# A change to a kernel

A Trainium2 kernel in raw Bass for eight cores. Each change is traced through the code before it is run; then its result is given, and at the end why.

## The inputs

From the reference program:

~~~python
kernel_name = 'mk_prb_d1_jaxref_r8_ec6bf3'
_drawn_inputs = setup_inputs
def setup_inputs(seed: int=0):
    np.random.seed(seed)
    _w = jnp.asarray
    def _L0_attn_setup():
        import jax, jax.numpy as jnp
        import numpy as np
        import math
        EMB = 128
        HEADS = 16
        B, S = (2, 256)
        key = jax.random.key(seed)
        k_x, k_wq, k_bq, k_wu, k_bu = jax.random.split(key, 5)
        lim = 1.0 / math.sqrt(EMB)
        x = jax.random.normal(k_x, (B, S, EMB), dtype=jnp.float32)
        wq = jax.random.uniform(k_wq, (EMB, EMB), jnp.float32, -lim, lim)
        bq = jax.random.uniform(k_bq, (EMB,), jnp.float32, -lim, lim)
        wu = jax.random.uniform(k_wu, (EMB, EMB), jnp.float32, -lim, lim)
        bu = jax.random.uniform(k_bu, (EMB,), jnp.float32, -lim, lim)
        return {'x': x, 'wq': wq, 'bq': bq, 'wu': wu, 'bu': bu}
    _L0_attn_in = _L0_attn_setup()
    def _L0_ffn_setup():
        import jax, jax.numpy as jnp
        import numpy as np
        D_IN, D_HID = (128, 512)
        def _ternary(key, shape):
            return jax.random.randint(key, shape, -1, 2).astype(jnp.float32)
        def _tlin(x, w, s):
            return jnp.einsum('bsi,oi->bso', x, w) * s
        key = jax.random.key(seed)
        ks = jax.random.split(key, 12)
        inv = lambda fan: 1.0 / np.sqrt(fan).astype(np.float32)
        return {'x': jax.random.normal(ks[0], (4, 256, D_IN), dtype=jnp.float32), 'w1_w': _ternary(ks[1], (D_HID, D_IN)), 'w1_s': jax.random.uniform(ks[2], (D_HID,), dtype=jnp.float32) * inv(D_IN), 'w2_w': _ternary(ks[3], (D_HID, D_IN)), 'w2_s': jax.random.uniform(ks[4], (D_HID,), dtype=jnp.float32) * inv(D_IN), 'h1_w': _ternary(ks[5], (D_HID, D_HID)), 'h1_s': jax.random.uniform(ks[6], (D_HID,), dtype=jnp.float32) * inv(D_HID), 'h2_w': _ternary(ks[7], (D_HID, D_HID)), 'h2_s': jax.random.uniform(ks[8], (D_HID,), dtype=jnp.float32) * inv(D_HID), 'w3_w': _ternary(ks[9], (D_IN, D_HID)), 'w3_s': jax.random.uniform(ks[10], (D_IN,), dtype=jnp.float32) * inv(D_HID)}
    _L0_ffn_in = _L0_ffn_setup()
    _d = {'L0_attn_x': _L0_attn_in['x'], 'L0_attn_wq': _L0_attn_in['wq'], 'L0_attn_bq': _L0_attn_in['bq'], 'L0_attn_wu': _L0_attn_in['wu'], 'L0_attn_bu': _L0_attn_in['bu'], 'L0_ffn_w1_w': _L0_ffn_in['w1_w'], 'L0_ffn_w1_s': _L0_ffn_in['w1_s'], 'L0_ffn_w2_w': _L0_ffn_in['w2_w'], 'L0_ffn_w2_s': _L0_ffn_in['w2_s'], 'L0_ffn_h1_w': _L0_ffn_in['h1_w'], 'L0_ffn_h1_s': _L0_ffn_in['h1_s'], 'L0_ffn_h2_w': _L0_ffn_in['h2_w'], 'L0_ffn_h2_s': _L0_ffn_in['h2_s'], 'L0_ffn_w3_w': _L0_ffn_in['w3_w'], 'L0_ffn_w3_s': _L0_ffn_in['w3_s']}
    _x0 = _d['L0_attn_x']
    _d['L0_attn_x'] = jax.random.normal(jax.random.fold_in(jax.random.key(seed), 1), (32, 256, 128), dtype=_x0.dtype)
    del _x0
    return _d
def setup_inputs(seed=0):
    import zlib
    import numpy as np
    out = dict(_drawn_inputs(seed))
    spreads = {}
    factors = {}
    for name, (base, spread) in spreads.items():
        noise = np.random.default_rng([zlib.crc32(name.encode()), seed]).standard_normal(out[name].shape)
        drawn = base * np.exp(spread * noise) if base else spread * noise
        out[name] = jnp.asarray(drawn.astype(out[name].dtype))
    for name, factor in factors.items():
        out[name] = (out[name] * factor).astype(out[name].dtype)
    return out
~~~

## The kernel

This version passes the check below. Parts that the changes do not touch are left out, as marked.

~~~python
from contextlib import ExitStack
import numpy as np
import concourse.bass as bass
from concourse import mybir
from concourse.alu_op_type import AluOpType as ALU
F32 = mybir.dt.float32
F32R = mybir.dt.float32r
I32 = mybir.dt.int32
I16 = mybir.dt.int16
ACT = mybir.ActivationFunctionType
AX = mybir.AxisListType
CORES = 8
BATCH, SEQ, EMB, HID = 32, 256, 128, 512
TOKENS = BATCH * SEQ // CORES
P = 128
HEADS = 16
HD = EMB // HEADS
NJ = EMB // HD
POS = SEQ
BLOCK_TOK = SEQ // NJ
EPS = 1e-5
SCORE_SCALE = 1.0 / float(np.sqrt(EMB))
TT = 512
TILES = TOKENS // TT
SUB = TT // P
SUBS = TOKENS // P
KB = HID // P
QUAD = 32
QUADS = P // QUAD
HALVES = QUAD // BLOCK_TOK
# ... lines 31 to 36 stand in the diff
W3 = H2 + KB * HID
WCOLS = W3 + KB * P
SECTIONS = (UP, H1), (H1, H2), (H2, W3), (W3, WCOLS)
LOADS = (UP, UP + 2 * P), (UP + 2 * P, UP + 4 * P), (UP + 4 * P, H1), (H1, H2), (H2, W3), (W3, WCOLS)
UP_LOAD = 0, 1, 2, 2
SCALES, BIAS_U = 0, 4 * KB + 1
IDENT = BIAS_U + 1
SMALL_A = IDENT + P
# ... lines 45 to 52 stand in the diff
UP_SLOTS = 3
SCORE_SLOTS = 3
WARM_UPS = 12
RING = 4
STORES = (0, 2), (2, 4), (4, 6), (6, 7), (7, 8)
def fast(nc, io, mem, sem, general):
    bank = mem["bank"]
    x_nat, xn_nat, xn_hi, xn_lo, xn_full = mem["rows"][:, 0], mem["rows"][:, 1], mem["xn_hi"], mem["xn_lo"], mem["xn_full"]
# ... lines 61 to 67 stand in the diff
    y_sum, scales = mem["y_sum"], mem["scales"]
    hidden_in = (up_hi, up_lo), (mid_hi, mid_lo)
    hidden_out = (mid_hi, mid_lo), (up_hi, up_lo)
# ... lines 71 to 77 stand in the diff
        return bank[:, 2 * (k % UP_SLOTS):2 * (k % UP_SLOTS) + 2]
    def hidden_bank(n):
        return bank[:, (4 + n) % 6]
    def score_slot(i):
        first = 2 * ((i + 1) % SCORE_SLOTS)
# ... lines 83 to 90 stand in the diff
        if s >= SUBS - 3:
            return bank[:, s - (SUBS - 3), 0:P]
        return sub_bank(s)[:, 2 * P:3 * P]
    with nc.Block() as block:
        @block.sync
        def _(sp):
            x = io["x"].rearrange("p (u s e) -> u p s e", u=TILES, s=SUB)
            def load_raw(n):
# ... lines 99 to 113 stand in the diff
                else:
                    sp.wait_ge(sem["attention_added"], end)
                sp.dma_start(io["out"][:, first * P:end * P], y_sum[:, first * P:end * P]).then_inc(sem["y_stored"], 16)
            sp.dma_start(x_nat[:, 0], x[0]).then_inc(sem["x_loaded0"], 16)
            sp.dma_start(mem["small"][:, 0:SMALL_A], io["small"][:, 0:SMALL_A]).then_inc(sem["small_a_loaded"], 16)
            sp.dma_start(x_nat[:, 1], x[1]).then_inc(sem["x_loaded1"], 16)
# ... lines 120 to 122 left out
            sp.wait_ge(sem["x_loaded0"], 16)
            load_raw(3)
            sp.dma_start(mem["small"][:, SMALL_A:SMALL], io["small"][:, SMALL_A:SMALL]).then_inc(sem["small_b_loaded"], 16)
# ... lines 126 to 131 stand in the diff
                store(first, end)
            general["sync"](sp)
# ... lines 134 to 140 stand in the diff
                nc.gpsimd.tensor_tensor(mem["rstd"][:, u], mem["var_eps"][:, u], mem["minus_half"][:], ALU.pow).then_inc(sem["rstd_ready"], 1)
            def round_up_weights(b):
                pool.wait_ge(sem[f"raw_loaded{UP_LOAD[b]}"], 16)
                at = UP + 2 * b * P
                nc.gpsimd.tensor_copy(w_hi[:, at:at + 2 * P], raw[:, at:at + 2 * P]).then_inc(sem["up_rounded"], 1)
            def round_weights(n):
# ... lines 147 to 153 stand in the diff
            def square_norms(u):
                pool.wait_ge(sem["q_added"], u + 1)
                q = q_full[:, u].rearrange("p s e -> p (s e)")
                nc.gpsimd.tensor_tensor(q_square[:, u], q, q, ALU.mult).then_inc(sem["squared"], 1)
                heads = q_square[:, u].rearrange("p (n d) -> p n d", d=HD)
                for step, half in enumerate((HD // 2, HD // 4, HD // 8)):
                    pool.wait_ge(sem["squared"], 4 * u + step + 1)
                    to = heads[:, :, 0:half] if half > 1 else mem["norms"][:, u * SUB * NJ:(u + 1) * SUB * NJ].unsqueeze(2)
                    nc.gpsimd.tensor_tensor(to, heads[:, :, 0:half], heads[:, :, half:2 * half], ALU.add).then_inc(sem["squared"], 1)
            def q_low(u):
                pool.wait_ge(sem["q_high_done"], u + 1)
                parts = q_parts[:, u].rearrange("p s j c d -> p (s j) c d")
                nc.gpsimd.tensor_tensor(parts[:, :, 1], q_full[:, u].rearrange("p s (j d) -> p (s j) d", d=HD), parts[:, :, 0].bitcast(F32),
                                        ALU.subtract).then_inc(sem["q_low_done"], 1)
            def gated_high(k):
                pool.wait_ge(sem["gated"], k + 1)
                nc.gpsimd.tensor_copy(up_hi[:, k // KB, k % KB], hf[:, k]).then_inc(sem["gated_high_pool"], 1)
            def gated_low(k):
# ... lines 172 to 177 stand in the diff
            round_up_weights(2)
            round_up_weights(3)
# ... lines 180 to 184 left out
            square_norms(0)
# ... lines 186 to 191 stand in the diff
            dve.memset(mid_lo[:, 0, 0].bitcast(F32), 0.0).then_inc(sem["zeros_set"], 1)
            dve.memset(mem["ones_row"][:], 1.0).then_inc(sem["ones_ready"], 1)
            def statistics(u):
                dve.wait_ge(sem[f"x_loaded{u}"], 16)
                for s in range(SUB):
                    nc.vector.bn_stats(out=mem["stats"][:, u, s], in_=x_nat[:, u, s]).then_inc(sem["stats_done"], 1)
            def variance(u):
                dve.wait_ge(sem["stats_done"], SUB * (u + 1))
                for s in range(SUB):
                    nc.vector.bn_aggr(out=mem["moments"][:, u, s], in_=mem["stats"][:, u, s]).then_inc(sem["moments_done"], 1)
                dve.wait_ge(sem["moments_done"], SUB * (u + 1))
                nc.vector.tensor_scalar(mem["var_eps"][:, u], mem["moments"][:, u, :, 1], EPS, None, ALU.add).then_inc(sem["var_ready"], 1)
            def centre(s):
                dve.wait_ge(sem["moments_done"], s + 1)
                nc.vector.tensor_scalar(xn_nat[:, 0, s], x_nat[:, 0, s], mem["moments"][:, 0, s, 0:1], None, ALU.subtract).then_inc(sem["centred"], 1)
            def scale(s):
                dve.wait_ge(sem["rstd_ready"], 1)
                dve.wait_ge(sem["centred"], s + 1)
                nc.vector.tensor_scalar(xn_nat[:, 0, s], xn_nat[:, 0, s], mem["rstd"][:, 0, s:s + 1], None, ALU.mult).then_inc(sem["scaled"], 1)
            def normalise(u):
                dve.wait_ge(sem["moments_done"], SUB * (u + 1))
                dve.wait_ge(sem["rstd_ready"], u + 1)
                for s in range(SUB):
                    nc.vector.tensor_scalar(xn_nat[:, u, s], x_nat[:, u, s], mem["moments"][:, u, s, 0:1], mem["rstd"][:, u, s:s + 1],
                                            ALU.subtract, ALU.mult).then_inc(sem["normed"], 1)
            def xn_low(u):
                dve.wait_ge(sem["transposed"], u + 1)
                dve.wait_ge(sem["xn_hi_done"], u + 1)
                nc.vector.tensor_tensor(xn_lo[:, u], sub_bank(u), xn_hi[:, u].bitcast(F32), ALU.subtract).then_inc(sem["xn_lo_done"], 1)
# ... lines 221 to 223 left out
                                        mem["bias_q"].unsqueeze(1).broadcast_to([P, SUB, P]), ALU.add).then_inc(sem["q_added"], 1)
# ... lines 225 to 230 left out
                dve.wait_ge(sem["gated_high_done"], k - 1)
                high, low = up_hi[:, k // KB, k % KB], up_lo[:, k // KB, k % KB]
                nc.vector.tensor_tensor(low, hf[:, k], high.bitcast(F32), ALU.subtract).then_inc(sem["gated_low_done"], 1)
# ... lines 234 to 243 left out
            def judge_weights(n):
                first, end = SECTIONS[n]
# ... lines 246 to 255 left out
            def largest_norms():
                dve.wait_ge(sem["squared"], 4 * TILES)
                nc.vector.tensor_reduce(out=mem["largest"][:, 0:1], in_=mem["norms"][:], axis=AX.X, op=ALU.max).then_inc(sem["largest_done"], 1)
            def peak_score():
                dve.wait_ge(sem["largest_flipped"], 1)
# ... lines 261 to 272 stand in the diff
                dve.wait_ge(sem["flag_steps"], 2)
# ... lines 274 to 276 left out
                nc.vector.tensor_scalar(mem["flag"][:], parts[:, 1:2], -1.0, None, ALU.not_equal).then_inc(sem["flag_ready"], 1)
            def turn(s):
                src = q_parts[:, s // SUB, s % SUB].bitcast(F32)
                dve.wait_ge(sem["q_low_done"], s // SUB + 1)
                if s < 2:
# ... lines 282 to 300 stand in the diff
                by_head = o_tok[:, s % 2].rearrange("p (j v) -> p j v", v=QUAD)
                dve.wait_ge(sem["o_turned"], s + 1)
                nc.vector.reciprocal(o_inv[:, s % 2], by_head[:, :, HD]).then_inc(sem["o_inverted"], 1)
                dve.wait_ge(sem["o_inverted"], s + 1)
                if s >= 2:
                    dve.wait_ge(sem["o_flipped"], s - 1)
                nc.vector.tensor_tensor(o_nat[:, s % 2].rearrange("p (j d) -> p j d", d=HD), by_head[:, :, 0:HD],
                                        o_inv[:, s % 2].unsqueeze(2).broadcast_to([P, NJ, HD]), ALU.mult).then_inc(sem["o_normed"], 1)
            def features_out(s):
                dve.wait_ge(sem["o_flipped"], s + 1)
                if s >= 2:
                    dve.wait_ge(sem["projected"], s - 1)
                nc.vector.tensor_copy(o_feat[:, 0, (s % 2) * P:(s % 2 + 1) * P], flip_area(s)).then_inc(sem["o_copied"], 1)
            def add_attention(s):
                dve.wait_ge(sem["projected"], s + 1)
                dve.wait_ge(sem["ff_added"], s // SUB + 1)
                to = y_sum[:, s * P:(s + 1) * P]
                nc.vector.scalar_tensor_tensor(out=to, in0=project_area(s), scalar=mem["bias_u"], in1=to, op0=ALU.add, op1=ALU.add
                                               ).then_inc(sem["attention_added"], 1)
            def add_feed_forward(u):
                dve.wait_ge(sem["down_done"], u + 1)
                dve.wait_ge(sem["xT_loaded"], 16)
                to = y_sum[:, u * TT:(u + 1) * TT]
# ... lines 324 to 344 left out
            for n in range(2 * UNITS):
# ... lines 346 to 364 left out
                if n == 11:
# ... lines 366 to 375 stand in the diff
            turn(3)
            add_feed_forward(1)
# ... lines 378 to 392 stand in the diff
        @block.scalar
# ... lines 394 to 402 stand in the diff
                nc.scalar.activation(xn_nat[:, 0, s], xn_nat[:, 0, s], ACT.Identity, scale=mem["rstd"][:, 0, s:s + 1]).then_inc(sem["scaled_act"], 1)
            def round_up_weights(b):
                act.wait_ge(sem[f"raw_loaded{UP_LOAD[b]}"], 16)
                at = UP + 2 * b * P
                nc.scalar.activation(w_hi[:, at:at + 2 * P], raw[:, at:at + 2 * P], ACT.Identity).then_inc(sem["up_rounded_act"], 1)
            def xn_high(u):
                act.wait_ge(sem["transposed"], u + 1)
                nc.scalar.activation(xn_hi[:, u], sub_bank(u), ACT.Identity).then_inc(sem["xn_hi_done"], 1)
            def xn_whole(u):
                act.wait_ge(sem["xn_lo_done"], u + 1)
                nc.scalar.activation(xn_full[:, u], sub_bank(u), ACT.Identity).then_inc(sem["xn_full_done"], 1)
# ... lines 414 to 420 left out
                nc.scalar.activation(up_hi[:, k // KB, k % KB], hf[:, k], ACT.Identity).then_inc(sem["gated_high_done"], 1)
            def q_high(u):
                act.wait_ge(sem["q_added"], u + 1)
# ... lines 424 to 438 left out
                act.wait_ge(sem["scores_done"], 2 * n + half + 1)
# ... lines 440 to 442 left out
                    act.wait_ge(sem["pv_done"], n - E_RING + 1)
# ... lines 444 to 446 left out
                act.wait_ge(sem["o_flipped"], s + 1)
                act.wait_ge(sem["projected"], s - 1)
                nc.scalar.activation(o_feat[:, 0, (s % 2) * P:(s % 2 + 1) * P], flip_area(s), ACT.Identity).then_inc(sem["tail_copied"], 1)
            def last_sums(s):
                act.wait_ge(sem["projected"], s + 1)
# ... lines 452 to 456 left out
            act.wait_ge(sem["ones_ready"], 1)
# ... lines 458 to 473 left out
            for n in range(2 * UNITS):
                gelu(n)
                if n < 2 * UNITS - 1:
# ... lines 477 to 479 left out
                if n == 3:
# ... lines 481 to 488 stand in the diff
                for half in range(2):
                    exponents(n, half)
            general["scalar"](act, last_blocks)
        @block.tensor
        def _(pe):
            def warm_up(times, to):
                for _ in range(times):
                    nc.tensor.matmul(to, zeros[:, 0:P], zeros, start=True, stop=True)
            def flip_inputs(u):
                for s in range(SUB) if u else (0, 2, 1, 3):
                    if u:
                        pe.wait_ge(sem["normed"], s + 1)
                    elif s < SUB // 2:
                        pe.wait_ge(sem["scaled"], s + 1)
                    else:
                        pe.wait_ge(sem["scaled_act"], s - SUB // 2 + 1)
                    last = nc.tensor.transpose(sub_bank(u)[:, s * P:(s + 1) * P], xn_nat[:, u, s], mem["ident"])
                last.then_inc(sem["transposed"], 1)
            def q_product(u):
                if u == 0:
                    pe.wait_ge(sem["small_b_loaded"], 16)
                pe.wait_ge(sem["xn_full_done"], u + 1)
                pe.wait_ge(sem["xn_hi_done"], u + 1)
                pe.wait_ge(sem["xn_lo_done"], u + 1)
                for s in range(SUB):
                    last = nc.tensor.matmul(sub_bank(u)[:, s * P:(s + 1) * P], xn_full[:, u, s * P:(s + 1) * P], mem["wq"], start=True, stop=True)
                last.then_inc(sem["q_product"], 1)
            def up(k):
                u, b = divmod(k, KB)
                if u == 0 and b == 1:
                    pe.wait_ge(sem["up_rounded_act"], 1)
                elif u == 0:
                    pe.wait_ge(sem["up_rounded"], max(b, 1))
                if b == 0:
                    pe.wait_ge(sem["xn_hi_done"], u + 1)
                if k >= UP_SLOTS:
                    pe.wait_ge(sem["gated"], k - UP_SLOTS + 1)
                for n, a in enumerate((xn_hi, xn_lo)):
                    if b == 0 and n == 1:
                        pe.wait_ge(sem["xn_lo_done"], u + 1)
                    for half in range(2):
                        at = UP + (2 * b + half) * P
                        last = nc.tensor.matmul(up_slot(k)[:, half], w_hi[:, at:at + P], a[:, u], start=(n == 0), stop=(n == 1))
                last.then_inc(sem["up_done"], 1)
            def hidden(n):
# ... lines 534 to 536 left out
                at = (H1, H2)[layer] + b * P
# ... lines 538 to 541 left out
                for i in range(KB):
                    if k == 0:
                        pe.wait_ge(sem["w_rounded"], layer * KB + i + 1)
                    if b == 0:
# ... lines 546 to 548 left out
                            pe.wait_ge(sem["gated_low_pool"], i + 1)
                        else:
                            pe.wait_ge(sem["gated_low_done"], u * KB + i - 1)
                    for part, h in enumerate((high, low)):
                        last = nc.tensor.matmul(hidden_bank(n), w_hi[:, at + i * HID:at + i * HID + P], h[:, u, i], start=(i == 0 and part == 0),
                                                stop=(i == KB - 1 and part == 1))
                last.then_inc(sem["hidden_done"], 1)
            def down(u):
                if u == 0:
                    pe.wait_ge(sem["w_rounded"], 2 * KB + 1)
# ... lines 559 to 565 stand in the diff
                        last = nc.tensor.matmul(sub_bank(u), w_hi[:, W3 + i * P:W3 + (i + 1) * P], h[:, u, i], start=(i == 0 and part == 0),
                                                stop=(i == KB - 1 and part == 1))
                last.then_inc(sem["down_done"], 1)
            def flip_largest():
                pe.wait_ge(sem["largest_done"], 1)
                pe.wait_ge(sem["q_added"], 1)
                nc.tensor.transpose(flip_area(0)[0:1], mem["largest"][:, 0:1], mem["ident"]).then_inc(sem["largest_flipped"], 1)
            def spread_peak():
                pe.wait_ge(sem["peak_done"], 1)
                pe.wait_ge(sem["ones_ready"], 1)
                nc.tensor.matmul(project_area(0)[:, 0:1], mem["ones_row"][:], mem["peak"][:, 0:1], start=True, stop=True).then_inc(sem["peak_spread"], 1)
            def flip_worst():
# ... lines 578 to 597 stand in the diff
                    pe.wait_ge(sem[f"moved{s % RING}"], 16 * (s // RING + 1))
                last = {}
                for c in range(CHUNKS):
# ... lines 601 to 614 stand in the diff
                        pe.wait_ge(sem["o_copied"], s - 1)
                    else:
                        pe.wait_ge(sem["attention_added"], s - 1)
                for c in range(CHUNKS):
# ... lines 619 to 625 stand in the diff
                pe.wait_ge(sem["o_normed"], s + 1)
                nc.tensor.transpose(flip_area(s), o_nat[:, s % 2], mem["ident"]).then_inc(sem["o_flipped"], 1)
            def project(s):
# ... lines 629 to 636 stand in the diff
                pe.wait_ge(sem["ff_added"], TILES)
                nc.tensor.matmul(project_area(s), mem["ident"], y_sum[:, s * P:(s + 1) * P], start=True, stop=False)
            def project_onto_sums(s):
                pe.wait_ge(sem["tail_copied"], s - (SUBS - 2) + 1)
                nc.tensor.matmul(project_area(s), mem["wu"], o_feat[:, 0, (s % 2) * P:(s % 2 + 1) * P], start=False, stop=True).then_inc(sem["projected"], 1)
# ... lines 642 to 654 left out
            for n in range(2 * UNITS - 1):
# ... lines 656 to 659 left out
                    q_product(1)
                if n == 10:
# ... lines 662 to 671 stand in the diff
            pe.wait_ge(sem["low_done"], 14)
            scores(0, (1,))
# ... lines 674 to 676 left out
            pe.wait_ge(sem["exp_done"], 1)
            scores(1, (1,))
            down(1)
            for n in range(2, GROUPS):
                s, h = divmod(n, HALVES)
                if n == GROUPS - 2:
                    ahead = pe.mark_branch_hint_location()
                pe.wait_ge(sem["exp_done"], 2 * n - 1)
# ... lines 685 to 691 stand in the diff
            project(SUBS - 3)
            weighted_values(GROUPS - 2)
            weighted_values(GROUPS - 1)
            flag = general["flagged"](pe)
            flip_outputs(SUBS - 2)
            old_sums(SUBS - 2)
            old_sums(SUBS - 1)
            general["tensor"](pe, flag, ahead, last_blocks)
def general_programs(nc, io, mem, sem):
    ring, pair, misc = mem["bank"][:, 0:4], mem["bank"][:, 4:6], mem["bank"][:, 6:8]
    xn, scales, y_sum = mem["xn_full"], mem["scales"], mem["y_sum"]
    raw = mem["raw"]
# ... lines 704 to 710 stand in the diff
    blocks = [(s, h, g) for s in range(SUBS) for h in range(HALVES) for g in range(QUADS)]
    per_sub = HALVES * QUADS
# ... lines 713 to 715 left out
    def flagged(engine):
        engine.wait_ge(sem["flag_ready"], 1)
        return engine.value_load(mem["flag"][0:1, 0:1])
    def sync(sp):
        flag = flagged(sp)
# ... lines 721 to 726 left out
    def gpsimd(pool):
        flag = flagged(pool)
        pool.wait_ge(sem["pv_done"], GROUPS)
        with pool.If(flag != 0):
            pool.memset(values, 1.0).then_inc(s_("ones_set"), 1)
    def tensor(pe, flag, ahead, last_blocks):
        def up(k, u, b):
            if k >= 1:
                pe.wait_ge(s_("gated"), k)
            for half in range(2):
                at = UP + (2 * b + half) * P
                last = nc.tensor.matmul(ring[:, half], raw[:, at:at + P], xn[:, u], start=True, stop=True)
            last.then_inc(s_("up_done"), 1)
        def hidden(n, layer, u, b):
# ... lines 741 to 744 left out
            h, at = ((hidden_a, H1), (hidden_b, H2))[layer]
            for i in range(KB):
                last = nc.tensor.matmul(ring[:, 0], raw[:, at + i * HID + b * P:at + i * HID + (b + 1) * P], h[:, u, i],
# ... lines 748 to 792 left out
            nc.tensor.matmul(ring[:, 3, 0:P], mem["wu"], o_feat, start=True, stop=True).then_inc(s_("projected"), 1)
        pe.br_eq(flag, 0, on_true="tensor_last", on_false="tensor_general").branch_hint(ahead)
# ... lines 795 to 812 left out
        flag = flagged(act)
        act.br_eq(flag, 0, on_true="scalar_last", on_false="scalar_general")
# ... lines 815 to 835 left out
    def vector(dve, flag, ahead):
# ... lines 837 to 857 left out
            nc.vector.tensor_copy(values[:, :, 0:HD], ring[:, 2, 0:CHUNKS * HD].rearrange("p (c d) -> p c d", d=HD)).then_inc(s_("v_out"), 1)
            dve.wait_ge(s_("scores_done"), n + 1)
            nc.vector.tensor_reduce(out=mem["row_max"][:], in_=ring[:, 0].rearrange("p (c k) -> p c k", c=CHUNKS), axis=AX.X, op=ALU.max
                                    ).then_inc(s_("max_done"), 1)
            dve.wait_ge(s_("max_done"), n + 1)
            nc.vector.tensor_scalar(mem["row_shift"][:], mem["row_max"][:], -SCORE_SCALE, None, ALU.mult).then_inc(s_("shift_ready"), 1)
            dve.wait_ge(s_("flipped"), n + 1)
            nc.vector.tensor_copy(key_probs.rearrange("p c q -> p (c q)"), ring[:, 1]).then_inc(s_("probs_out"), 1)
        def outputs(s):
# ... lines 867 to 875 left out
            nc.vector.tensor_copy(o_feat, misc[:, 1, 0:P]).then_inc(s_("o_copied"), 1)
            dve.wait_ge(s_("projected"), s + 1)
            dve.wait_ge(s_("ff_added"), TILES)
            to = y_sum[:, s * P:(s + 1) * P]
            nc.vector.scalar_tensor_tensor(out=to, in0=ring[:, 3, 0:P], scalar=mem["bias_u"], in1=to, op0=ALU.add, op1=ALU.add
                                           ).then_inc(s_("attention_added"), 1)
        dve.br_eq(flag, 0, on_true="vector_end", on_false="vector_general").branch_hint(ahead)
        with nc.body("vector_general", valid_engines=[dve.engine]):
# ... lines 884 to 887 left out
            for s in range(SUBS):
# ... lines 889 to 892 left out
            dve.br("vector_end")
# ... lines 894 to 903 stand in the diff
    "max_done shift_ready exp_done flipped probs_out pv_done o_turned o_inverted o_normed o_flipped o_copied projected attention_added").split()]
INPUTS = ("x", "xT", "weights", "small")
def build(nc, arrays):
    io = {n: nc.dram_tensor(f"in_{n}", arrays[f"in_{n}"].shape, F32, kind="ExternalInput").ap() for n in INPUTS}
    io["out"] = nc.dram_tensor("out_T", (EMB, TOKENS), F32, kind="ExternalOutput").ap()
    with ExitStack() as keep:
        mem = {}
        def sbuf(stack, name, shape, dtype=F32):
            mem[name] = stack.enter_context(nc.sbuf_tensor(name, shape, dtype))
        def psum(stack, name, shape):
            mem[name] = stack.enter_context(nc.psum_tensor(name, shape, F32))
        for name, shape, dtype in (
                ("small", [P, SMALL], F32), ("y_sum", [P, TOKENS], F32),
                ("xn_full", [P, TILES, TT], F32), ("q_full", [P, TILES, SUB, P], F32),
# ... lines 918 to 937 stand in the diff
            fast(nc, io, mem, sem, general_programs(nc, io, mem, sem))
def kernel(L0_attn_x, L0_attn_wq, L0_attn_bq, L0_attn_wu, L0_attn_bu, L0_ffn_w1_w, L0_ffn_w1_s, L0_ffn_w2_w, L0_ffn_w2_s,
# ... lines 940 to 942 left out
    def laid(a):
        return np.ascontiguousarray(np.asarray(a))
    def inputs_down(w):
# ... lines 946 to 960 stand in the diff
    nc = bacc.Bacc("TRN2", target_bir_lowering=False, num_devices=1)
    build(nc, arrays[0])
    result = run_bass_kernel_spmd(nc, arrays, core_ids=list(range(CORES)))
    return laid(np.concatenate([r["out_T"].T for r in result.results])).reshape(BATCH, SEQ, EMB)
~~~

## The check

Each version is built for the chip and then run in the instruction-level simulator with its race detector on. The run must end, and the outputs must be finite and agree with the reference within bounds. A version can fail by a data race, a semaphore race, a deadlock, NaN or inf, wrong values, a read of memory that it has not written, or a refusal by the build. The simulator fills memory that was never written with NaN and refuses most reads of bytes that still belong to an earlier tile.

## Change 1, to the kernel above

~~~diff
--- before.py
+++ after.py
@@ -31,6 +31,8 @@
 PARTS = QUAD // HD
 CHUNKS = POS // P
 GROUPS = SUBS * HALVES
+PAIRS = NJ // CHUNKS
+PAIR = CHUNKS * HD
 UP = 0
 H1 = UP + 2 * HID
 H2 = H1 + KB * HID
@@ -45,8 +47,7 @@
 WQ = SMALL_A
 BIAS_Q = WQ + P
 WU = BIAS_Q + P
-PICK = WU + P
-SMALL = PICK + QUADS * HD
+SMALL = WU + P
 LARGEST_EXPONENT = 60.0
 E_RING = 3
 UNITS = TILES * KB
@@ -61,7 +62,8 @@
     raw, w_hi = mem["raw"], mem["w_hi"]
     hf, silu_out = mem["hf"], mem["probs"][:, E_RING - 1].rearrange("p h g n -> p (h g) n")
     up_hi, up_lo, mid_hi, mid_lo = mem["up_hi"], mem["up_lo"], mem["mid_hi"], mem["mid_lo"]
-    q_full, v_aug, probs = mem["q_full"], mem["v_aug"], mem["probs"]
+    q_full, v_flat, probs = mem["q_full"], mem["v_flat"], mem["probs"]
+    v_aug = hf[:].rearrange("p k t -> p (k t)").rearrange("p (s n f) -> p s n f", s=SUBS, n=P // BLOCK_TOK)
     q_square = mem["o_feat"]
     q_parts, turned = mem["q_parts"], mem["rows"][:].rearrange("p n u s e -> p n u (s e)")
     o_tok, o_inv, o_nat, o_feat = mem["o_tok"], mem["o_inv"], mem["o_nat"], mem["o_feat"]
@@ -71,7 +73,7 @@
     zeros = mid_lo[:, 0, 0]
     moved_slots = xn_hi[:], xn_lo[:], mid_hi[:, :, 0], mid_hi[:, :, 1]
     def keys(s):
-        return moved_slots[s % RING][:, 0].rearrange("p (h n) -> p h n", h=HALVES)
+        return moved_slots[s % RING][:, 0].rearrange("p (h c n) -> p h c n", h=HALVES, c=CHUNKS)
     def queries(s):
         return moved_slots[s % RING][:, 1].rearrange("p (h n) -> p h n", h=HALVES)
     def up_slot(k):
@@ -83,8 +85,8 @@
         return bank[:, first:first + 2]
     def sub_bank(s):
         return bank[:, 6 + s % 2]
-    def values_area(s):
-        return sub_bank(s)[:, 0:P]
+    def weighted(s, h, c, g):
+        return v_aug[:, s, g * HALVES + h].rearrange("p (v b) -> p b v", b=CHUNKS)[:, c]
     def flip_area(s):
         return sub_bank(s)[:, P:2 * P]
     def project_area(s):
@@ -99,15 +101,23 @@
                 first, end = LOADS[n]
                 sp.dma_start(raw[:, first:end], io["weights"][:, first:end]).then_inc(sem[f"raw_loaded{n}"], 16)
             def move_turned(s):
-                sp.wait_ge(sem["turned"], 2 * (s + 1))
+                sp.wait_ge(sem["turned"], (CHUNKS + 1) * (s + 1))
                 if s < 2:
                     sp.wait_ge(sem["up_done"], UNITS)
                 elif s < RING:
                     sp.wait_ge(sem["hidden_done"], 2 * UNITS)
                 else:
                     sp.wait_ge(sem["scores_done"], 2 * HALVES * (s - RING + 1))
-                    sp.wait_ge(sem["v_done"], s - RING + 1)
                 sp.dma_start(moved_slots[s % RING].bitcast(F32), turned[:, s % 2]).then_inc(sem[f"moved{s % RING}"], 16)
+            def move_values(u):
+                sp.wait_ge(sem["v_spread"], CHUNKS * (u + 1))
+                if u == 0:
+                    sp.wait_ge(sem["gated_high_done"], UNITS - 2)
+                    sp.wait_ge(sem["gated_low_done"], UNITS - 2)
+                    sp.wait_ge(sem["gated_low_pool"], 2)
+                for n in range(P // BLOCK_TOK):
+                    sp.dma_start(v_aug[:, u * SUB:(u + 1) * SUB, n, 0:PAIR], v_flat[n * BLOCK_TOK:(n + 1) * BLOCK_TOK, u].rearrange("t m s e -> t (m s) e")
+                                 ).then_inc(sem[f"v_moved{u}"], 16)
             def store(first, end):
                 if end > SUBS - 2:
                     sp.wait_ge(sem["tail_added"], end - (SUBS - 2))
@@ -126,6 +136,8 @@
             sp.dma_start(y_sum[:], io["xT"]).then_inc(sem["xT_loaded"], 16)
             load_raw(4)
             load_raw(5)
+            for u in range(TILES):
+                move_values(u)
             for s in range(SUBS):
                 move_turned(s)
             for first, end in STORES:
@@ -134,7 +146,6 @@
         @block.gpsimd
         def _(pool):
             pool.memset(mem["minus_half"][:], -0.5).then_inc(sem["const_set"], 1)
-            pool.memset(v_aug[:], 1.0).then_inc(sem["ones_set"], 1)
             pool.wait_ge(sem["const_set"], 1)
             def power(u):
                 pool.wait_ge(sem["var_ready"], u + 1)
@@ -147,7 +158,7 @@
                 first, end = SECTIONS[n]
                 pool.wait_ge(sem[f"raw_loaded{n + 2}"], 16)
                 for at in range(first, end, HID):
-                    if n == 1 and at == first + 2 * HID:
+                    if n == 1 and at == first + 3 * HID:
                         gated_high(1)
                         gated_low(1)
                     nc.gpsimd.tensor_copy(w_hi[:, at:at + HID], raw[:, at:at + HID]).then_inc(sem["w_rounded"], 1)
@@ -172,6 +183,11 @@
                 pool.wait_ge(sem["gated_high_pool"], k + 1)
                 high, low = up_hi[:, k // KB, k % KB], up_lo[:, k // KB, k % KB]
                 nc.gpsimd.tensor_tensor(low, hf[:, k], high.bitcast(F32), ALU.subtract).then_inc(sem["gated_low_pool"], 1)
+            def set_ones():
+                pool.wait_ge(sem["gated_high_done"], UNITS - 2)
+                pool.wait_ge(sem["gated_low_done"], UNITS - 2)
+                pool.wait_ge(sem["gated_low_pool"], 2)
+                pool.memset(v_aug[:, :, :, PAIR:], 1.0).then_inc(sem["ones_set"], 1)
             power(0)
             round_up_weights(0)
             power(1)
@@ -186,6 +202,7 @@
             q_low(1)
             square_norms(1)
             round_weights(3)
+            set_ones()
             general["gpsimd"](pool)
         @block.vector
         def _(dve):
@@ -261,12 +278,10 @@
                 nc.vector.tensor_reduce(out=mem["peak"][:, 0:1], in_=flip_area(0)[0:1], axis=AX.X, op=ALU.max).then_inc(sem["peak_done"], 1)
             def shift():
                 dve.wait_ge(sem["peak_spread"], 1)
-                dve.wait_ge(sem["v_done"], 1)
                 nc.vector.tensor_scalar(mem["shift"][:], project_area(0)[:, 0:1], -SCORE_SCALE, None, ALU.mult).then_inc(sem["shift_ready"], 1)
             def raise_flag():
                 parts = mem["flag_parts"]
                 dve.wait_ge(sem["worst_flipped"], 1)
-                dve.wait_ge(sem["v_done"], 2)
                 dve.wait_ge(sem["peak_done"], 1)
                 nc.vector.tensor_reduce(out=mem["peak"][:, 1:2], in_=flip_area(1)[0:1], axis=AX.X, op=ALU.max).then_inc(sem["flag_steps"], 1)
                 nc.vector.tensor_scalar(parts[:, 0:1], mem["peak"][:, 0:1], LARGEST_EXPONENT / SCORE_SCALE, None, ALU.is_le).then_inc(sem["flag_steps"], 1)
@@ -282,19 +297,11 @@
                     dve.wait_ge(sem["transposed"], TILES)
                 else:
                     dve.wait_ge(sem[f"moved{(s - 2) % RING}"], 16 * ((s - 2) // RING + 1))
-                nc.vector.transpose(turned[:, s % 2, 0].rearrange("p (h j t) -> p j h t", h=HALVES, j=NJ),
-                                    src.rearrange("p j c d -> p j (c d)").unsqueeze(2).broadcast_to([P, NJ, 2, 2 * HD])).then_inc(sem["turned"], 1)
+                for c in range(CHUNKS):
+                    nc.vector.transpose(turned[:, s % 2, 0].rearrange("p (h c t m) -> p c m h t", h=HALVES, c=CHUNKS, m=PAIRS)[:, c],
+                                        src.rearrange("p (m b) c d -> p b m (c d)", b=CHUNKS)[:, c].unsqueeze(2).broadcast_to([P, PAIRS, 2, 2 * HD])).then_inc(sem["turned"], 1)
                 nc.vector.transpose(turned[:, s % 2, 1].rearrange("p (h j t) -> p j h t", h=HALVES, j=NJ),
                                     src.unsqueeze(3).broadcast_to([P, NJ, 2, 2, HD])).then_inc(sem["turned"], 1)
-            def values_out(s):
-                dve.wait_ge(sem["v_done"], s + 1)
-                if s == 0:
-                    dve.wait_ge(sem["ones_set"], 1)
-                if s >= 2:
-                    dve.wait_ge(sem["pv_done"], HALVES * (s - 1))
-                    dve.wait_ge(sem["o_flipped"], s - 1)
-                nc.vector.tensor_copy(v_aug[:, s % 2].rearrange("p h c g v -> p (h c g) v")[:, :, 0:HD],
-                                      values_area(s).rearrange("p (n d) -> p n d", d=HD)).then_inc(sem["v_out"], 1)
             def turn_outputs(s):
                 dve.wait_ge(sem["pv_done"], HALVES * (s + 1))
                 nc.vector.transpose(o_tok[:, s % 2], sub_bank(s)).then_inc(sem["o_turned"], 1)
@@ -366,10 +373,8 @@
                     peak_score()
                 if n == 13:
                     shift()
-                    values_out(0)
                 if n == 14:
                     raise_flag()
-                    values_out(1)
                 hidden_low(n)
             turn(2)
             add_feed_forward(0)
@@ -378,15 +383,12 @@
             for s in range(SUBS - 2):
                 turn_outputs(s)
                 if s == SUBS - 3:
-                    features_out(s)
-                values_out(s + 2)
-                if s < SUBS - 3:
-                    features_out(s)
+                    ahead = dve.mark_branch_hint_location()
+                    flag = general["flagged"](dve)
+                features_out(s)
                 if s + RING < SUBS:
                     turn(s + RING)
                 add_attention(s)
-            ahead = dve.mark_branch_hint_location()
-            flag = general["flagged"](dve)
             turn_outputs(SUBS - 2)
             turn_outputs(SUBS - 1)
             general["vector"](dve, flag, ahead)
@@ -394,9 +396,11 @@
         def _(act):
             def load_table(function):
                 nc.scalar.activation(mem["table_row"][:], mem["ones_row"][0:1, 0:1], function).then_inc(sem["tables_loaded"], 1)
-            def round_pick():
-                act.wait_ge(sem["small_b_loaded"], 16)
-                nc.scalar.activation(mem["pick"][:], mem["small"][:, PICK:PICK + QUADS * HD], ACT.Identity).then_inc(sem["pick_ready"], 1)
+            def spread_values(u):
+                act.wait_ge(sem["q_added"], u + 1)
+                for c in range(CHUNKS):
+                    nc.scalar.activation(v_flat[:, u].rearrange("p m s (d c) -> p c m s d", c=CHUNKS)[:, c], q_full[:, u].rearrange("p s (m c d) -> p c m s d", m=PAIRS, c=CHUNKS)[:, c],
+                                         ACT.Identity).then_inc(sem["v_spread"], 1)
             def scale(s):
                 act.wait_ge(sem["rstd_ready"], 1)
                 act.wait_ge(sem["centred"], s + 1)
@@ -481,8 +485,10 @@
                     q_high(0)
                 if n == 4:
                     q_high(1)
+                if n == 5:
+                    spread_values(0)
                 if n == 6:
-                    round_pick()
+                    spread_values(1)
             act.wait_ge(sem["tables_loaded"], 2)
             load_table(ACT.Exp)
             for n in range(GROUPS):
@@ -559,7 +565,6 @@
                     pe.wait_ge(sem["shift_ready"], 1)
                 else:
                     pe.wait_ge(sem["flag_ready"], 1)
-                pe.wait_ge(sem["v_out"], u + 1)
                 for i in range(KB):
                     pe.wait_ge(sem["low_done"], UNITS + u * KB + i + 1)
                     for part, h in enumerate((up_hi, up_lo)):
@@ -578,20 +583,6 @@
                 pe.wait_ge(sem["worst_ready"], 1)
                 pe.wait_ge(sem["q_added"], 2)
                 nc.tensor.transpose(flip_area(1)[0:1], mem["largest"][:, 1:2], mem["ident"]).then_inc(sem["worst_flipped"], 1)
-            def values(s):
-                pe.wait_ge(sem[f"moved{s % RING}"], 16 * (s // RING + 1))
-                if s == 0:
-                    pe.wait_ge(sem["pick_ready"], 1)
-                if s < 2:
-                    pe.wait_ge(sem["q_added"], s + 1)
-                    pe.wait_ge(sem["peak_done"], 1)
-                else:
-                    pe.wait_ge(sem["o_turned"], s - 1)
-                for piece in range(HALVES * CHUNKS):
-                    h, c = divmod(piece, CHUNKS)
-                    last = nc.tensor.matmul(values_area(s)[:, piece * QUADS * HD:(piece + 1) * QUADS * HD], keys(s)[:, h, c * P:(c + 1) * P],
-                                            mem["pick"][:], start=True, stop=True)
-                last.then_inc(sem["v_done"], 1)
             def scores(n, halves):
                 s, h = divmod(n, HALVES)
                 if h == 0:
@@ -601,14 +592,16 @@
                     for g in range(2 * halves[0], 2 * halves[-1] + 2):
                         rows = slice(g * QUAD, (g + 1) * QUAD)
                         to = score_slot(2 * n + g // 2)[:, g % 2, c * POS:(c + 1) * POS]
-                        last = nc.tensor.matmul(to, keys(s)[rows, h, c * P:(c + 1) * P], queries(s)[rows, h], start=True, stop=True)
+                        last = nc.tensor.matmul(to, keys(s)[rows, h, c], queries(s)[rows, h], start=True, stop=True)
                         if c == CHUNKS - 1 and g % 2 == 1:
                             last.then_inc(sem["scores_done"], 1)
             def weighted_values(n):
                 s, h = divmod(n, HALVES)
                 pe.wait_ge(sem["exp_done"], 2 * n + 2)
                 if h == 0:
-                    pe.wait_ge(sem["v_out"], s + 1)
+                    pe.wait_ge(sem[f"v_moved{s // SUB}"], 16 * (P // BLOCK_TOK))
+                    if s == 0:
+                        pe.wait_ge(sem["ones_set"], 1)
                     if s < 2:
                         pe.wait_ge(sem["ff_added"], s + 1)
                     elif s == SUBS - 1:
@@ -619,7 +612,7 @@
                     for g in range(QUADS):
                         rows = slice(g * QUAD, (g + 1) * QUAD)
                         out = sub_bank(s)[rows].rearrange("p (j t) -> p j t", j=NJ)[:, :, h * BLOCK_TOK:(h + 1) * BLOCK_TOK]
-                        last = nc.tensor.matmul(out, v_aug[:, s % 2, h, c, g], probs[:, n % E_RING, g // 2, g % 2, c * POS:(c + 1) * POS],
+                        last = nc.tensor.matmul(out, weighted(s, h, c, g), probs[:, n % E_RING, g // 2, g % 2, c * POS:(c + 1) * POS],
                                                 start=(c == 0), stop=(c == CHUNKS - 1))
                 last.then_inc(sem["pv_done"], 1)
             def flip_outputs(s):
@@ -629,8 +622,6 @@
                 pe.wait_ge(sem["o_copied"], s + 1)
                 if s == SUBS - 3:
                     pe.wait_ge(sem["exp_done"], 2 * GROUPS - 2)
-                else:
-                    pe.wait_ge(sem["v_out"], s + 3)
                 nc.tensor.matmul(project_area(s), mem["wu"], o_feat[:, 0, (s % 2) * P:(s % 2 + 1) * P], start=True, stop=True).then_inc(sem["projected"], 1)
             def old_sums(s):
                 pe.wait_ge(sem["exp_done"], 2 * GROUPS)
@@ -662,10 +653,8 @@
                     flip_largest()
                 if n == 12:
                     spread_peak()
-                    values(0)
                 if n == 13:
                     flip_worst()
-                    values(1)
             pe.wait_ge(sem["low_done"], 12)
             scores(0, (0,))
             hidden(2 * UNITS - 1)
@@ -685,7 +674,6 @@
                 scores(n, (0, 1))
                 weighted_values(n - 2)
                 if h == 0 and s >= 2:
-                    values(s)
                     flip_outputs(s - 2)
                 if h == 1 and 2 <= s < SUBS - 1:
                     project(s - 2)
@@ -704,7 +692,7 @@
     hidden_a = mem["hf"][:].rearrange("p (u b) t -> p u b t", u=TILES)
     hidden_b = mem["probs"][:, 0:TILES].rearrange("p u i j t -> p u (i j) t")
     gate_out = mem["probs"][:, E_RING - 1, 0, 0]
-    heads, values = mem["rows"][:, 0, 0].rearrange("p s e -> p (s e)").rearrange("p (h n) -> p h n", h=HALVES), mem["v_aug"][:, 0, 0, :, 0]
+    heads, values = mem["rows"][:, 0, 0].rearrange("p s e -> p (s e)").rearrange("p (h n) -> p h n", h=HALVES), mem["values"][:]
     row_probs, key_probs = (mem["probs"][:, 0, 0, half].rearrange("p (c k) -> p c k", c=CHUNKS) for half in range(2))
     o_tok, o_inv, o_nat, o_feat = mem["o_tok"][:, 0], mem["o_inv"][:, 0], mem["o_nat"][:, 0], mem["o_feat"][:, 0, 0:P]
     units = [(u, b) for u in range(TILES) for b in range(KB)]
@@ -894,10 +882,10 @@
         nc.switch_bb("vector_end")
     return {"sync": sync, "gpsimd": gpsimd, "tensor": tensor, "scalar": scalar, "vector": vector, "flagged": flagged}
 SEMS = ("x_loaded0 x_loaded1 small_a_loaded small_b_loaded raw_loaded0 raw_loaded1 raw_loaded2 raw_loaded3 raw_loaded4 raw_loaded5 xT_loaded y_stored zeros_set tables_loaded const_set "
-        "var_ready centred scaled scaled_act ones_ready pick_ready stats_done moments_done rstd_ready normed transposed xn_hi_done xn_full_done xn_lo_done up_rounded up_rounded_act w_rounded "
+        "var_ready centred scaled scaled_act ones_ready stats_done moments_done rstd_ready normed transposed xn_hi_done xn_full_done xn_lo_done up_rounded up_rounded_act w_rounded "
         "q_product q_added q_high_done q_low_done turned moved0 moved1 moved2 moved3 ones_set squared largest_done largest_flipped peak_done peak_spread shift_ready "
         "weights_judged up_done silu_done gated gated_high_done gated_high_pool gated_low_done gated_low_pool hidden_done gelu_done high_done last_high_done low_done down_done ff_added "
-        "v_done v_out scores_done exp_done pv_done o_turned o_inverted o_normed o_flipped o_copied projected attention_added tail_copied tail_added "
+        "v_spread v_moved0 v_moved1 scores_done exp_done pv_done o_turned o_inverted o_normed o_flipped o_copied projected attention_added tail_copied tail_added "
         "worst_ready worst_flipped flag_steps flag_ready").split()
 GENERAL_SEMS = [f"general_{n}" for n in (
     "xT_loaded stored up_done silu_done gated hidden_done gelu_done down_done ff_added heads_turned v_done v_out ones_set scores_done "
@@ -918,20 +906,20 @@
                 ("ones_row", [1, P], F32), ("peak", [1, 2], F32), ("largest", [P, 2], F32), ("flag", [1, 1], I32)):
             sbuf(keep, name, shape, dtype)
         for name, first, end in (("scales", SCALES, BIAS_U), ("bias_u", BIAS_U, IDENT), ("ident", IDENT, SMALL_A), ("wq", WQ, BIAS_Q),
-                                 ("bias_q", BIAS_Q, WU), ("wu", WU, PICK)):
+                                 ("bias_q", BIAS_Q, WU), ("wu", WU, SMALL)):
             mem[name] = mem["small"][:, first:end]
         sem = {n: keep.enter_context(nc.semaphore(n)) for n in SEMS + GENERAL_SEMS}
         psum(keep, "bank", [P, 8, TT])
         with ExitStack() as own:
             for name, shape, dtype in (
                     ("rows", [P, 2, TILES, SUB, P], F32), ("xn_hi", [P, TILES, TT], F32R), ("xn_lo", [P, TILES, TT], F32R),
-                    ("w_hi", [P, WCOLS], F32R), ("pick", [P, QUADS * HD], F32R), ("flag_parts", [1, 2], F32), ("row_max", [P, CHUNKS], F32), ("row_shift", [P, CHUNKS], F32), ("table_row", [1, 1], F32),
+                    ("w_hi", [P, WCOLS], F32R), ("flag_parts", [1, 2], F32), ("row_max", [P, CHUNKS], F32), ("row_shift", [P, CHUNKS], F32), ("table_row", [1, 1], F32),
                     ("stats", [P, TILES, SUB, 6], F32), ("moments", [P, TILES, SUB, 2], F32), ("rstd", [P, TILES, SUB], F32), ("var_eps", [P, TILES, SUB], F32), ("minus_half", [P, SUB], F32),
                     ("raw", [P, WCOLS], F32), ("low_bits", [P, len(SECTIONS)], F32),
                     ("hf", [P, 8, TT], F32),
                     ("up_hi", [P, TILES, KB, TT], F32R), ("up_lo", [P, TILES, KB, TT], F32R), ("mid_hi", [P, TILES, KB, TT], F32R), ("mid_lo", [P, TILES, KB, TT], F32R),
                     ("norms", [P, SUBS * NJ], F32), ("shift", [P, 1], F32),
-                    ("q_parts", [P, TILES, SUB, NJ, 2, HD], F32R), ("v_aug", [P, 2, HALVES, CHUNKS, QUADS, QUAD], F32),
+                    ("q_parts", [P, TILES, SUB, NJ, 2, HD], F32R), ("v_flat", [P, TILES, PAIRS, SUB, PAIR], F32), ("values", [P, CHUNKS, QUAD], F32),
                     ("probs", [P, E_RING, 2, 2, CHUNKS * POS], F32), ("o_tok", [P, 2, TT], F32), ("o_inv", [P, 2, NJ], F32), ("o_nat", [P, 2, P], F32),
                     ("o_feat", [P, TILES, TT], F32)):
                 sbuf(own, name, shape, dtype)
@@ -946,15 +934,10 @@
         return np.asarray(w).T.reshape(-1, P, w.shape[0]).transpose(1, 0, 2).reshape(P, -1)
     def columns(v):
         return np.asarray(v).reshape(-1, P).T
-    pick = np.zeros((QUADS, PARTS, HD, QUADS, HD), np.float32)
-    for g in range(QUADS):
-        for d in range(HD):
-            pick[g, 0:2, d, g, d] = 1
     up_pairs = np.stack([inputs_down(w).reshape(P, KB, P) for w in (L0_ffn_w1_w, L0_ffn_w2_w)], axis=2).reshape(P, -1)
     weights = laid(np.concatenate([up_pairs] + [inputs_down(w) for w in (L0_ffn_h1_w, L0_ffn_h2_w, L0_ffn_w3_w)], axis=1))
     small = [columns(v) for v in (L0_ffn_w1_s, L0_ffn_w2_s, L0_ffn_h1_s, L0_ffn_h2_s, L0_ffn_w3_s, L0_attn_bu)]
-    small += [np.eye(P, dtype=np.float32), np.asarray(L0_attn_wq).T, np.tile(np.asarray(L0_attn_bq), (P, 1)), np.asarray(L0_attn_wu).T,
-              pick.reshape(P, QUADS * HD)]
+    small += [np.eye(P, dtype=np.float32), np.asarray(L0_attn_wq).T, np.tile(np.asarray(L0_attn_bq), (P, 1)), np.asarray(L0_attn_wu).T]
     small = laid(np.concatenate(small, axis=1))
     x = laid(L0_attn_x).reshape(CORES, TOKENS, EMB)
     arrays = [{"in_x": laid(mine.reshape(SUBS, P, EMB).transpose(1, 0, 2).reshape(P, SUBS * EMB)), "in_xT": laid(mine.T), "in_weights": weights, "in_small": small} for mine in x]
~~~

### Trace

1. The hunks in order.
- Constants: adds PAIRS=8 and PAIR=16, drops PICK.
- `v_aug` becomes a view of `hf` (8 subs, 8 blocks, 64 floats).
- `keys` splits into h, c, n; `weighted` replaces `values_area`.
- SP: `turned` wait is 3 per sub, the `v_done` wait is gone, `move_values` is new.
- Pool: ones memset moves late; `gated_high(1)` and `gated_low(1)` run one round later.
- DVE: `v_done` waits and `values_out` removed, key transpose split in two, flag load earlier.
- ACT: `round_pick` becomes `spread_values`.
- PE: `values` and the `v_out` waits removed; waits on `v_moved` and `ones_set` added.
- General: `values` gets its own tensor. Semaphores, tensors and the host `pick` follow.

2. Key layout. `turned[:, s%2, 0]` has 512 floats = h2, c2, t16, m8. For chunk c the output is [P,8,2,16] with steps 1, 256, 8. The input takes heads j=2m+c as [P,8,16], broadcast to [P,8,2,16]. Each m is one 32x32 block per quadrant, and both sides have three free dims, as the query transpose has. `keys(s)[rows, h, c]` is 32 by 128, with key column t*8+m for head 2m+c.

3. Do the values follow that order? `spread_values` writes `v_flat[token,u,m,s,2d+c]` from q at head 2m+c, element d. For block n, `move_values` reads partitions 16n..16n+15 as [16,32,16] and writes [128,4,16]. Both hold 8192 floats. Walked in order, the source is t, m, s, e, and the destination is p=(t,m), s, e, so p=t*8+m. Block n=2g+h means tokens 32g+16h+t, which are the tokens of quadrant g, half h. `weighted` takes every second float of 64: 8 values, then 24 ones. Index 8, read by `by_head[:, :, HD]`, is 1, so the denominator is right. Both DMA sides keep partitions in dim 0 and step later dims inside a row, as the Trainium skill's DMA page requires. The two sides differ in shape with equal counts; no printed line refuses that.

4. Operands. The ACT input has free steps 16, 128, 1 and the output 64, 16, 2, each [8,4,8], SBUF to SBUF. The stationary operand of the weighted product is [128,32] fp32 with step 2, output 32 partitions. The Pool memset is in SBUF. Space: `v_aug` 4096 B, `pick` 128 B and 128 B of `small` go; `v_flat` 4096 B and `values` 256 B come. Net zero.

5. Is `hf` dead when `v_aug` is written? `v_aug[:, s]` is exactly `hf[:, s]`. The readers are `gated_high` and `gated_low`. Pool handles k=0,1 (`gated_low_pool` 2). ACT and DVE handle k=2..7: DVE waits `gated_high_done` k-1, at most 6, and `hidden` waits `gated_low_done` u*KB+i-1, at most 6. UNITS-2=6, so the waits cover all eight slots, for SP and for Pool. The DVE writes of `hf` precede those reads through `gated`.

6. Could the left-out `gelu` also use `hf`? `scores(0,(0,))` waits `low_done` 12 and writes slot 0, banks 2 and 3, last used by hidden 10 and 11. The second half waits 14 for banks 4 and 5, used by hidden 12 and 13. Releasing banks on `low_done` fits a low step that reads the full value from PSUM. Nothing printed puts a hidden result in `hf` on the fast path, although the lines themselves are left out.

7. Who writes `v_aug` before its first read? DMAs write floats 0:16 and the memset writes 16:64, disjoint bytes. PE waits `v_moved0` 16*8=128 at s=0 and `v_moved1` at s=4, with only the total used, so the eight DMAs sharing a semaphore are unambiguous under the skill's DMA page. `ones_set` 1 at s=0 covers every sub, the memset being one instruction. Nothing on the fast path rewrites `v_aug` later, so the lost `pv_done` recycling waits have no subject. `v_flat` is read after `v_spread` 2 and 4, both increments from ACT.

8. Deadlock by the new SP order? `move_values(0)` needs ACT past gelu 5 and `move_values(1)` needs gelu 6; those need hidden 5 and 6, which PE issues before `scores(0)` asks for `moved0`. `turn(2)` comes after the DVE loop. `set_ones` waits on counts that owe nothing to it. Pool's position first+3*HID=1536 is inside the 2048-wide section, so `gated_low(1)` still runs; the three roundings before it need only `raw_loaded3`.

9. Removed waits and banks 6 and 7. `shift` reads `project_area(0)`; the next PE write of bank 6 is `down(0)`, after `shift_ready`. `raise_flag` reads bank 7; `down(1)` waits `flag_ready`. In the tail, `flip_outputs(0)` waits `o_normed` 1, which follows the DVE read of the whole bank. `project(0)` waits `o_copied` 1, and `weighted_values(4)` waits `attention_added` 1. The removed `v_out` wait guarded only the `values_area` copy.

10. DVE order, s=0: `turn_outputs`, `features_out`, `turn(4)` on `moved2` 16, `add_attention`. PE at n=4 flips 0, at n=5 projects 0, at n=6 needs `attention_added` 1: no ring. At s=5, `features_out(5)` needs the flip at n=14, and `weighted_values(14)` needs `o_copied` 6, which follows. The early flag load waits `flag_ready`, already reached through `down(1)`.

11. Key slot reuse: with `values` gone, the only reader is `scores`. `move_turned(4)` waits `scores_done` 4, all of sub 0. `turned` reaches 3 per sub: 3 for s=0, 12 for s=3, 24 for s=7, equal to the waits. The general path's `values` is [P,2,32] as before, and its writes of `hf` on DVE come after `turn_outputs(7)`, `pv_done` 16.

12. Weighing. No count, layout or bank order failed. The riskiest access is the DMA into `v_aug` over `hf`; the three gated waits in `move_values` and the 128 count on `v_moved` close it. What remains is the unequal DMA shapes and the unprinted gelu lines. The forecast is that the version passes.

Verdict before the run: it passes the check (chance of passing: 84 in 100).

### Result

The version passed the check. It also gave the right result on a Trainium2 chip.

## Why change 1 passed

A near version deadlocked:

~~~text
DeadlockException: Deadlock detected!
simulate(): machine quiescent with 34 timeline(s) still parked — deadlock:
  core 0 I-1302: parked on SemWait { wait: SyncWait { sync_type: semaphore, id: 155, ant_name: Some("hidden_done"), wait_mode: sem_ge_imm, wait_value: Some(16), wait_reg: None }, receive_overhead_ns: 8 }
  core 0 I-193: parked on SemWait { wait: SyncWait { sync_type: semaphore, id: 167, ant_name: Some("pv_done"), wait_mode: sem_ge_imm, wait_value: Some(16), wait_reg: None }, receive_overhead_ns: 8 }
[cut]
~~~

From that version to this one (the hunks that bear on the fault; 2 others are left out):

~~~diff
--- before.py
+++ after.py
@@ -111,5 +111,5 @@
                 sp.dma_start(moved_slots[s % RING].bitcast(F32), turned[:, s % 2]).then_inc(sem[f"moved{s % RING}"], 16)
             def move_values(u):
-                sp.wait_ge(sem["v_spread"], u + 1)
+                sp.wait_ge(sem["v_spread"], CHUNKS * (u + 1))
                 if u == 0:
                     sp.wait_ge(sem["gated_high_done"], UNITS - 2)
@@ -398,6 +399,7 @@
             def spread_values(u):
                 act.wait_ge(sem["q_added"], u + 1)
-                nc.scalar.activation(v_flat[:, u].rearrange("p m s (d c) -> p m s d c", c=CHUNKS), q_full[:, u].rearrange("p s (m c d) -> p m s d c", m=PAIRS, c=CHUNKS),
-                                     ACT.Identity).then_inc(sem["v_spread"], 1)
+                for c in range(CHUNKS):
+                    nc.scalar.activation(v_flat[:, u].rearrange("p m s (d c) -> p c m s d", c=CHUNKS)[:, c], q_full[:, u].rearrange("p s (m c d) -> p c m s d", m=PAIRS, c=CHUNKS)[:, c],
+                                         ACT.Identity).then_inc(sem["v_spread"], 1)
             def scale(s):
                 act.wait_ge(sem["rstd_ready"], 1)
@@ -484,4 +486,8 @@
                 if n == 4:
                     q_high(1)
+                if n == 5:
+                    spread_values(0)
+                if n == 6:
+                    spread_values(1)
             act.wait_ge(sem["tables_loaded"], 2)
             load_table(ACT.Exp)
~~~

The riskiest point is the new chain feeding the first scores. `move_values` sits on SP before every `move_turned(s)`, so a missing `v_spread` would block all key moves. The printed calls after gelu 5 and 6 give `v_spread` 2 and then 4, which meets `CHUNKS * (u + 1)`.

In the near version `spread_values` was defined, but the ACT loop never called it. `v_spread` stayed 0 while `move_values(0)` waited for 1 (`u + 1`). SP therefore issued no `move_turned`, and `moved0` never came. PE calls `scores(0, (0,))` before `hidden(2 * UNITS - 1)`, so it stopped there. The message fits: one instruction is parked on `hidden_done` 16, the last hidden product, and one on `pv_done` 16, the count that `general["gpsimd"]` waits for. The printed part of the message does not show the SP wait, but `spread_values` holds the only increment of `v_spread`, so without its calls that wait cannot pass.

The deciding rule comes from the code: an in-order queue stops at a wait whose increment no issued instruction makes.

The other danger, `v_aug` lying over `hf`, is closed by the waits on `gated_high_done` 6, `gated_low_done` 6 and `gated_low_pool` 2. They cover all eight slots. A version without them is not run.

The trace in hindsight. The forecast was right. Step 8 decided it: it checked that `spread_values` after gelu 5 and 6 needs only hidden products that PE issues before `scores(0)`. Steps 5 and 7 closed the overlay on `hf` and the count of 128. Step 6 rested on the left-out `gelu` and low-part lines, and step 12 kept that doubt and the unequal DMA shapes open. The result settles both for this build: it was accepted, the simulator found no conflict, and the chip run was correct.

To carry over. When a new stage's wait is placed on a queue ahead of existing transfers, check that its producer is actually called, not only defined, and that the call needs nothing queued behind that wait.
